# A change to a kernel

A Trainium2 kernel in raw Bass. Each change is traced through the code before it is run; then its result is given, and at the end why.

## The inputs

From the reference program:

~~~python
kernel_name = 'mk_xattn_ffn_d2_seqx_r8_6f5bc6'
~~~

The reference program's inputs, by name, type and shape:

~~~text
x: float32 [4, 256, 256]
ctx_2048: float32 [4, 512, 256]
mask_BxS2_ik0: int32 [4, 512]
L0_xattn_Wq: float32 [256, 256]
L0_xattn_bq: float32 [256]
L0_xattn_Wk: float32 [256, 256]
L0_xattn_bk: float32 [256]
L0_xattn_Wv: float32 [256, 256]
L0_xattn_bv: float32 [256]
L0_xattn_Wo: float32 [256, 256]
L0_xattn_bo: float32 [256]
L0_xattn_ln_gamma: float32 [256]
L0_xattn_ln_beta: float32 [256]
L0_xattn_residual_scale: float32 []
L0_ffn_w_router: float32 [8, 256]
L0_ffn_wg: float32 [8, 640, 256]
L0_ffn_wu: float32 [8, 640, 256]
L0_ffn_wd: float32 [8, 256, 640]
L0_ffn_sg: float32 [2, 640, 256]
L0_ffn_su: float32 [2, 640, 256]
L0_ffn_sd: float32 [2, 256, 640]
L1_xattn_Wq: float32 [256, 256]
L1_xattn_bq: float32 [256]
L1_xattn_Wkv: float32 [256, 512]
L1_xattn_bkv: float32 [512]
L1_xattn_Wp: float32 [256, 256]
L1_xattn_bp: float32 [256]
L1_ffn_Wr: float32 [256, 8]
L1_ffn_Wg: float32 [8, 256, 176]
L1_ffn_Wu: float32 [8, 256, 176]
L1_ffn_Wd: float32 [8, 176, 256]
L1_ffn_Sg: float32 [256, 704]
L1_ffn_Su: float32 [256, 704]
L1_ffn_Sd: float32 [704, 256]
L1_ffn_Wsg: float32 [256, 1]
~~~

## The kernel

This version passes the check below. Parts that the changes do not touch are left out, as marked.

~~~python
import math
from contextlib import ExitStack
import concourse.bass as bass
from concourse import mybir
F32 = mybir.dt.float32
F32R = mybir.dt.float32r
BF16 = mybir.dt.bfloat16
F16 = mybir.dt.float16
I32 = mybir.dt.int32
ALU = mybir.AluOpType
ACT = mybir.ActivationFunctionType
AX = mybir.AxisListType
P = 128
BATCH, SEQ, KEYS, D = 4, 256, 512, 256
H, HD = 16, 16
NT = BATCH * SEQ // P
NK = BATCH * KEYS // P
KT = KEYS // P
QT = SEQ // P
C = D // P
ROW = 32
# ... lines 22 to 27 stand in the diff
EXP_CLIP = math.exp(CLIP)
EXP_FLOOR = math.exp(-CLIP)
TILE = 2 * P
TILES = BATCH * SEQ * 2 // TILE + NE - 1
class FeedForward:
    def __init__(self, name, width, steps, ring, ahead, before, after):
        self.name, self.width, self.steps = name, width, steps
        self.ring, self.ahead, self.before, self.after = ring, ahead, before, after
        self.reach, self.last = ring // steps, NE + before + after - 1
FFN0 = FeedForward("f0", width=128, steps=5, ring=5, ahead=2, before=1, after=1)
# ... lines 38 to 40 left out
for _name, _cols in (("q0", D), ("k0", D), ("v0", D), ("o0", D), ("r0", NE),
                     ("kv1", 2 * D), ("q1", D), ("p1", D), ("r1", NE + 2)):
    WEIGHTS[_name] = (_at, _cols)
    _at += C * _cols
WCOLS = _at
CUT = WEIGHTS["kv1"][0]
ROWS = {n: i * D for i, n in enumerate(("bv0", "bo0", "gamma", "beta", "bq1", "bk1", "bv1", "bp1"))}
def warm_up(pe, bank, lhs, rhs, matmuls=10):
    for _ in range(matmuls):
# ... lines 50 to 52 left out
class Chain:
    def __init__(self, eng, sh):
        self.eng, self.sh = eng, sh
    def __call__(self, ins):
        self.each((ins,))
    def each(self, instructions):
        for ins in instructions:
            self.sh.dve_steps += 1
            ins.then_inc(self.sh.dve_step, 1)
        self.eng.wait_ge(self.sh.dve_step, self.sh.dve_steps)
def setup_block(nc, sh, dram, sem):
    with ExitStack() as ctx:
# ... lines 65 to 76 left out
        with nc.Block() as block:
            @block.sync
            def _(sp):
                sp.dma_start(sh.x[:, :, :], dram["x"]).then_inc(x_in, 16)
                sp.dma_start(weights_raw[:, 0:CUT], dram["weights"][:, 0:CUT]).then_inc(w0_in, 16)
                sp.dma_start(weights_raw[:, CUT:], dram["weights"][:, CUT:]).then_inc(w1_in, 16)
                sp.wait_ge(x_in, 16)
            @block.tensor
            def _(pe):
                pe.wait_ge(pool_set, 2)
                transpose_split_pe(pe, sh, 0, xn, banks)
            @block.scalar
            def _(act):
                act.dma_start(mask_i[:, :], dram["mask"]).then_inc(small_in, 16)
                act.dma_start(sh.rows[:, :], dram["rows"].to_broadcast([P, len(ROWS) * D])).then_inc(small_in, 16)
                act.dma_start(sh.rs[:, :], dram["rs"].to_broadcast([P, 1])).then_inc(small_in, 16)
                act.dma_start(sh.bias_q0[:, :], dram["bq0"]).then_inc(small_in, 16)
                act.dma_start(sh.bias_k0[:, :], dram["bk0"]).then_inc(small_in, 16)
                norm_act(act, sh, 0, rstd)
                transpose_split_act(act, sh, 0, banks)
            @block.gpsimd
            def _(pool):
# ... lines 99 to 118 left out
                pool.tensor_scalar(sh.w_hi[1][:, :], weights_raw[:, CUT:], 1.0, 0.0, ALU.mult, ALU.add).then_inc(w1_split, 1)
                pool.wait_ge(w1_split, 1)
                pool.tensor_tensor(sh.w_lo[1][:, :], weights_raw[:, CUT:], sh.w_hi[1][:, :].bitcast(F32),
                                   ALU.subtract).then_inc(w1_split, 1)
                pool.wait_ge(w1_split, 2)
            @block.vector
            def _(dve):
# ... lines 126 to 128 left out
                for t in range(NT):
                    dve.tensor_scalar(xn[:, t, :], sh.x[:, t, :], aggr[:, t, 0:1], rstd[:, t:t + 1],
                                      ALU.subtract, ALU.mult).then_inc(sh.xn_ready, 1)
# ... lines 132 to 146 left out
def transpose_split_pe(pe, sh, turn, source, banks):
    for n in range(2 * C):
        half, c = n // C, n % C
# ... lines 150 to 153 left out
        last.then_inc(sh.turned, 1)
def transpose_split_act(act, sh, turn, banks):
    for n in range(2 * C):
        half, c = n // C, n % C
        act.wait_ge(sh.turned, 2 * C * turn + n + 1)
        act.activation(sh.xt_hi[:, c, half * 512:(half + 1) * 512], banks[n][:, :], ACT.Copy).then_inc(sh.hi_ready, 1)
def transpose_split_dve(dve, sh, turn, banks):
    for n in range(2 * C):
        half, c = n // C, n % C
        cols = slice(half * 512, (half + 1) * 512)
        dve.wait_ge(sh.hi_ready, 2 * C * turn + n + 1)
        dve.tensor_tensor(sh.xt_lo[:, c, cols], banks[n][:, :], sh.xt_hi[:, c, cols].bitcast(F32),
                          ALU.subtract).then_inc(sh.lo_ready, 1)
# ... lines 167 to 174 left out
def weight(sh, name, c, lo=0, hi=None):
# ... lines 176 to 189 left out
def norm_block(nc, sh, sem, tag, router, experts, dram):
    with ExitStack() as ctx:
        def sb(name, shape, dt=F32):
            return ctx.enter_context(nc.sbuf_tensor(f"{name}_{tag}", shape, dt))
# ... lines 194 to 205 left out
        parts = [sb(f"part{i}", [P, NT, NE]) for i in range(2)]
# ... lines 207 to 214 left out
        with nc.Block() as block:
            @block.sync
            def _(sp):
                experts.load_first(sp, dram)
            @block.gpsimd
            def _(pool):
                experts.split_first(pool)
            @block.tensor
            def _(pe):
                transpose_split_pe(pe, sh, turn, xn, banks)
                pe.wait_ge(sh.hi_ready, 2 * C * (turn + 1))
                pe.wait_ge(sh.lo_ready, 2 * C * (turn + 1))
                for t in range(NT):
                    cols = slice(t * P, (t + 1) * P)
                    last = three_pass(pe, logits[:, t, :],
                                      lambda c: (sh.xt_hi[:, c, cols], sh.xt_lo[:, c, cols]),
                                      lambda c: weight(sh, router, c), start=True, stop=True)
                last.then_inc(logits_ready, 1)
                pe.wait_ge(chosen_ready, 1)
                for shift in range(1, NT + 1):
                    pe.matmul(rank[:, shift:NT + 1, :], sh.all_ones[:, :], chosen[:, 0:NT + 1 - shift, :],
                              start=shift == 1, stop=False, skip_group_check=True)
                pe.matmul(rank[:, 0:NT, :], sh.before_me[:, :], chosen[:, :, :], start=False, stop=True,
                          skip_group_check=True).then_inc(rank_ready, 1)
            @block.scalar
            def _(act):
                norm_act(act, sh, turn, rstd)
                transpose_split_act(act, sh, turn, banks)
                act.wait_ge(asked, 1)
                act.activation(scores[:, :, :], scores[:, :, :], ACT.Exp,
                               scale=-1.0 if router == "r0" else 1.0).then_inc(answered, 1)
                if router == "r1":
                    act.activation(gate[:, :], gate[:, :], ACT.Exp, scale=-1.0).then_inc(answered, 1)
# ... lines 248 to 322 left out
def attention0_block(nc, sh, dram, sem):
    W = QT * P
# ... lines 325 to 327 left out
    flat_parts = {"flat_q": nc.dram_tensor("flat_q_halves", (2, 2, P, W), F32, kind="Internal").ap(),
                  "flat_k": nc.dram_tensor("flat_k_halves", (2, 2, P, KEYS), F32, kind="Internal").ap()}
    with ExitStack() as ctx:
        def sb(name, shape, dt=F32):
            return ctx.enter_context(nc.sbuf_tensor(name, shape, dt))
        ctx_raw = sb("ctx_raw", [P, C, KEYS])
# ... lines 334 to 336 left out
        queries = [sb(f"queries{i}", [P, H // 2, W], F32R) for i in range(2)]
        keys = [sb(f"keys{i}", [P, H // 4, KEYS], F32R) for i in range(2)]
        values = [sb(f"values{i}", [P, KT, H // 2, ROW]) for i in range(2)]
# ... lines 340 to 342 left out
        proj = [ctx.enter_context(nc.psum_tensor(f"proj{i}", [P, 512], F32)) for i in range(2)]
        score = [ctx.enter_context(nc.psum_tensor(f"score0_{i}", [P, 4, W], F32)) for i in range(2)]
        out = [ctx.enter_context(nc.psum_tensor(f"out0_{i}", [P, 512], F32)) for i in range(2)]
        ctx_in, ctx_hi_done, ctx_split, clip_turn = sem("ctx_in"), sem("ctx_hi_done"), sem("ctx_split"), sem("clip_turn")
# ... lines 347 to 352 left out
        with nc.Block() as block:
# ... lines 354 to 411 left out
            def _(pe):
# ... lines 413 to 459 left out
                with pe.Fori(0, BATCH) as b:
                    for g in range(QUADS):
                        group, n = QUADS * b + g, 2 * b + g // 2 + 2
                        batch = (b + 1) % BATCH
# ... lines 464 to 497 left out
            def _(act):
                def high(n, half):
                    for k, (dst, bias, cols) in enumerate(((flat_q, sh.bias_q0, W), (flat_k, sh.bias_k0, KEYS))):
# ... lines 501 to 503 left out
                        act.activation(dst[0][:, :], proj[k][:, 0:cols], ACT.Identity,
                                       bias=bias[:, half:half + 1]).then_inc(proj_hi, 1)
# ... lines 506 to 526 left out
            def _(dve):
# ... lines 528 to 533 left out
                def take_values(half, count):
                    dve.wait_ge(v_done, count)
                    at = ROWS["bv0"] + half * P
                    bias = sh.rows[:, at:at + P].rearrange("p (h d) -> p h d", h=H // 2)
# ... lines 538 to 541 left out
                def finish(group, batch, quad):
                    dve.wait_ge(turn_done, group + 3)
                    turned = proj[1][:, 0:QT * P].rearrange("p (t h d) -> p t h d", t=QT, h=4)
# ... lines 545 to 571 left out
                with dve.Fori(0, BATCH) as b:
                    for g in range(QUADS):
# ... lines 574 to 581 left out
                        batch = b if g else (b + BATCH - 1) % BATCH
# ... lines 583 to 586 left out
def project_block(nc, sh, sem, tag, name):
    with ExitStack() as ctx:
        def sb(n, shape, dt=F32):
            return ctx.enter_context(nc.sbuf_tensor(f"{n}_{tag}", shape, dt))
# ... lines 591 to 597 left out
        with nc.Block() as block:
            if name == "o0":
                @block.sync
                def _(sp):
                    sp.wait_ge(blank_set, 1)
                    own = sh.rows_in.rearrange("b s p d -> (b s p d)").rearrange(
                        "(p b c) -> p b c", p=P, c=2 * D)
                    sp.dma_start(own, blank[:, :].unsqueeze(1).to_broadcast([P, TILES + 3, 2 * D])).then_inc(rows_blank, 16)
                    sp.wait_ge(rows_blank, 16)
            @block.tensor
            def _(pe):
                transpose_split_pe(pe, sh, turn, sh.heads, banks)
                for t in range(NT):
                    if t % 4 == 0:
                        pe.wait_ge(sh.hi_ready, 2 * C * turn + C * (t // 4 + 1))
                        pe.wait_ge(sh.lo_ready, 2 * C * turn + C * (t // 4 + 1))
                    cols = slice(t * P, (t + 1) * P)
                    last = three_pass(pe, outs[t // 2][:, (t % 2) * D:(t % 2 + 1) * D],
                                      lambda c: (sh.xt_hi[:, c, cols], sh.xt_lo[:, c, cols]),
                                      lambda c: weight(sh, name, c), start=True, stop=True)
                    if t % 2:
                        last.then_inc(out_done, 1)
            @block.scalar
            def _(act):
                transpose_split_act(act, sh, turn, banks)
                if name == "o0":
                    norm_act(act, sh, turn, rstd)
                else:
                    act.sem_inc(sh.std_ready, 1)
# ... lines 627 to 654 left out
                def _(pool):
                    pool.memset(blank[:, :], 0.0).then_inc(blank_set, 1)
                    pool.tensor_tensor(sh.x[:, :, :], sh.x[:, :, :], sh.rows[:, ROWS["beta"]:ROWS["beta"] + D].unsqueeze(
                        1).to_broadcast([P, NT, D]), ALU.add).then_inc(beta_added, 1)
# ... lines 659 to 661 left out
        def sb(n, shape, dt=F32):
            return ctx.enter_context(nc.sbuf_tensor(f"{n}_{tag}", shape, dt))
# ... lines 664 to 693 left out
def experts_block(nc, sh, dram, sem, own):
    ffn = own.ffn
    w, K, S, L, tag = ffn.width, ffn.steps, ffn.ring, ffn.ahead, ffn.name
    HALF = NT * P // 2
    TH = NT // 2
# ... lines 699 to 707 left out
    with ExitStack() as ctx:
        def sb(n, shape, dt=F32):
            return ctx.enter_context(nc.sbuf_tensor(f"{n}_{tag}", shape, dt))
# ... lines 711 to 721 left out
        gate = [ctx.enter_context(nc.psum_tensor(f"gate{i}_{tag}", [P, 512], F32)) for i in range(2)]
        up = [ctx.enter_context(nc.psum_tensor(f"up{i}_{tag}", [P, 512], F32)) for i in range(2)]
        y = [ctx.enter_context(nc.psum_tensor(f"y{i}_{tag}", [P, 512], F32)) for i in range(4)]
        pair, turn_bank, row_y = (gate[0], up[0], gate[1]), up[1], (y[2], y[3], y[0])
# ... lines 726 to 739 left out
        def nth(step, it=0):
            return it * (GK // S) + (KA + step) // S
        with nc.Block() as block:
# ... lines 743 to 785 left out
            def _(pool):
                for t in range(NT):
                    for i in range(2):
                        pool.indirect_dma_start(
                            all_in, bass.IndirectOffsetOnAxis(ap=own.place[:, i, t:t + 1], axis=0),
                            own.xn[:, t, :], None).then_inc(rows_sent, 16)
                for i in range(G):
                    pool.wait_ge(rows_stored[i], 16 + 16 * (TILES // G + (i == G - 1)))
                for t in range(NT):
                    for i in range(2):
                        pool.indirect_dma_start(
                            back[i][:, t, :], None, all_out,
                            bass.IndirectOffsetOnAxis(ap=own.place[:, i, t:t + 1], axis=0)).then_inc(fetched[t // TH], 16)
                for half in range(2):
                    pool.wait_ge(fetched[half], 32 * TH)
            @block.tensor
            def _(pe):
# ... lines 803 to 851 left out
                pe.wait_ge(added, TH)
# ... lines 853 to 883 left out
            def _(act):
# ... lines 885 to 904 left out
                with act.Fori(0, TILES // G) as it:
                    for l in range(GK):
                        v, tile = it * GK + l, it * G + l // K
                        act.wait_ge(up_done, v + UA + 1)
                        act.activation(third(silu, l), pair[l % 3][0:w, 0:TILE], ACT.Silu).then_inc(silu_done, 1)
# ... lines 910 to 930 left out
            def _(dve):
                def low(step, s):
                    dve.wait_ge(w_hi_done, step + 1)
                    dve.tensor_tensor(lo[s][:, :], raw[s][:, :], hi[s][:, :].bitcast(F32),
                                      ALU.subtract).then_inc(w_lo_done, 1)
                def rows_hidden_low(l, tick):
                    dve.wait_ge(hi_done, tick + 1)
                    dve.tensor_tensor(third(hid_lo, l), third(hid, l), third(hid_hi, l).bitcast(F32),
                                      ALU.subtract).then_inc(hid_ready, 1)
                def rows_low(i, tile):
                    dve.wait_ge(rows_hi_done, tile + 1)
                    dve.tensor_tensor(rows_lo[i % G][:, :, :].rearrange("p c n -> p (c n)"), turn_bank[:, :],
                                      rows_hi[i % G][:, :, :].rearrange("p c n -> p (c n)").bitcast(F32),
                                      ALU.subtract).then_inc(rows_lo_done, 1)
                def hidden(u, tick, freed):
                    dve.wait_ge(silu_done, tick + 1)
                    dve.tensor_tensor(hid[u % 2][:, :], silu[u % 2][:, :], up[u % 2][0:w, :],
                                      ALU.mult).then_inc(mul_done, 1)
# ... lines 949 to 953 left out
                    dve.tensor_tensor(hid_lo[u % 2][:, :], hid[u % 2][:, :], hid_hi[u % 2][:, :].bitcast(F32),
                                      ALU.subtract).then_inc(hid_ready, 1)
# ... lines 956 to 962 left out
                def mix(half, done):
                    tiles = range(half * TH, (half + 1) * TH)
                    dve.wait_ge(fetched[half], 32 * TH)
                    for i in range(2):
                        for t in tiles:
                            dve.scalar_tensor_tensor(
                                out=sh.x[:, t, :], in0=back[i][:, t, :], scalar=own.share[:, i, t:t + 1],
                                in1=sh.x[:, t, :], op0=ALU.mult, op1=ALU.add).then_inc(mixed, 1)
# ... lines 971 to 981 left out
                dve.sem_inc(y_read, 2)
                with dve.Fori(0, TILES // G) as it:
                    for l in range(GK):
                        v, tile, s = it * GK + l, it * G + l // K, (KA + l + L) % S
                        dve.wait_ge(silu_done, v + UA + 1)
                        dve.tensor_tensor(third(hid, l), third(silu, l), pair[l % 3][0:w, TILE:2 * TILE],
                                          ALU.mult).then_inc(mul_done, 1)
# ... lines 989 to 999 left out
                    if u == UB - 1:
                        mix(0, 0)
                add(0, DA + V + UB - 1)
                mix(1, NT)
                add(1, DA + V + UB)
                dve.wait_ge(added, 2 * NT)
                dve.wait_ge(mixed, 2 * NT)
def keys1_block(nc, sh, dram, sem):
    with ExitStack() as ctx:
# ... lines 1009 to 1023 stand in the diff
        rstd, xn = sb("rstd", [P, NT]), sh.heads
        ints_ready, ints_staged = sem("ints_ready_k1"), sem("ints_staged_k1")
        ctx_in, ctx_hi_done, ctx_split = sem("ctx_in_k1"), sem("ctx_hi_k1"), sem("ctx_split_k1")
# ... lines 1027 to 1035 stand in the diff
                with sp.Fori(0, BATCH + 1) as b:
                    sp.wait_ge(ctx_split, b + 1)
# ... lines 1038 to 1056 stand in the diff
                pe.sem_inc(turned, 1)
                def project(batch):
                    pe.wait_ge(ctx_split, batch + 2)
                    for kt in range(KT):
                        rows = slice(kt * P, (kt + 1) * P)
                        pe.wait_ge(kv_read, batch * KT + kt + 1)
                        three_pass(pe, kv[kt][:, :], lambda c: (ctx_hi[:, c, rows], ctx_lo[:, c, rows]),
                                   lambda c: weight(sh, "kv1", c), start=True, stop=True).then_inc(kv_done, 1)
                transpose_split_pe(pe, sh, 3, xn, kv)
                pe.wait_ge(sh.lo_ready, 4 * 2 * C)
                project(0)
# ... lines 1068 to 1074 stand in the diff
                            hp, kt = 2 * (n % TB) + j // KT, j % KT
                            at = kt * H + 2 * hp
                            last = pe.transpose(turn[n % 2][:, j * P:(j + 1) * P],
                                                (stage, stage_int)[n // TB][:, at:at + 2, :, :].rearrange("p h a d -> p (h a d)"),
                                                sh.ident_bf[:, :])
                        last.then_inc(turned, 1)
            @block.scalar
            def _(act):
                norm_act(act, sh, 3, rstd)
                transpose_split_act(act, sh, 3, kv)
                act.sem_inc(stacked, 2)
                with act.Fori(0, BATCH) as b:
                    act.wait_ge(ints_ready, b + 1)
                    act.wait_ge(turned, b * 2 * TB + 1)
                    act.activation(stage_int[:, :, 0:3, :], scaled[:, :, :].unsqueeze(2).to_broadcast([P, KH, 3, HD]),
                                   ACT.Copy).then_inc(ints_staged, 1)
                    for n in range(2 * TB):
                        act.wait_ge(turned, b * 2 * TB + n + 2)
                        pair = 2 * (n % TB)
                        act.activation((sh.k_stack, sh.ki_stack)[n // TB][:, pair:pair + 2, bass.ds(b * KEYS, KEYS)],
                                       turn[n % 2][:, :].rearrange("p (h k) -> p h k", h=2),
                                       ACT.Copy).then_inc(stacked, 1)
            @block.vector
# ... lines 1098 to 1114 stand in the diff
                        nonlocal n
                        n += 1
                        ins.then_inc(dve_step, 1)
                        dve.wait_ge(dve_step, b * STEPS + n)
                    for kt in range(KT):
                        dve.wait_ge(kv_done, b * KT + kt + 2)
                        dve.tensor_tensor(keys[:, kt * H:(kt + 1) * H, :].rearrange("p h d -> p (h d)"),
                                          kv[kt][:, 0:D], sh.rows[:, ROWS["bk1"]:ROWS["bk1"] + D], ALU.add)
                        dve.tensor_tensor(values[:, b * KT + kt, :], kv[kt][:, D:2 * D],
                                          sh.rows[:, ROWS["bv1"]:ROWS["bv1"] + D], ALU.add).then_inc(kv_read, 1)
                    dve.wait_ge(kv_read, KT + (b + 1) * KT)
# ... lines 1126 to 1160 stand in the diff
            return ctx.enter_context(nc.sbuf_tensor(f"{n}_q1", shape, dt))
# ... lines 1162 to 1172 stand in the diff
                    cols = slice(t * P, (t + 1) * P)
                    last = three_pass(pe, bank[t // 2][:, (t % 2) * D:(t % 2 + 1) * D],
                                      lambda c: (sh.xt_hi[:, c, cols], sh.xt_lo[:, c, cols]),
                                      lambda c: weight(sh, "q1", c), start=True, stop=True)
                    if t % 2:
                        last.then_inc(q_done, 1)
                for n in range(TH // 16):
                    pe.wait_ge(staged, n // (TH // 32) + 1)
# ... lines 1181 to 1187 stand in the diff
                    last.then_inc(turned, 1)
            @block.scalar
            def _(act):
                for n in range(TH // 16):
                    act.wait_ge(turned, n + 1)
# ... lines 1193 to 1198 stand in the diff
                def take(t):
                    dve.wait_ge(q_done, t // 2 + 1)
# ... lines 1201 to 1207 stand in the diff
                    scale = sh.q_scale[:, own, 0]
                    step(dve.tensor_reduce(scale, queries[:, own, :], AX.X, ALU.max, apply_absolute_value=True))
                    step(dve.tensor_scalar(scale, scale, 1.0 / 127.0, 1e-8, ALU.mult, ALU.max))
# ... lines 1211 to 1217 stand in the diff
                    step(dve.tensor_scalar(now, now, MAGIC, -MAGIC, ALU.add, ALU.add))
                    step(dve.tensor_tensor(now, now, scale.unsqueeze(2).to_broadcast([P, TH // 2, HD]), ALU.mult))
                    step(dve.tensor_copy(parts[:, :, 0, :], now))
                    step(dve.tensor_tensor(now, now, parts[:, :, 0, :], ALU.subtract))
                    step(dve.tensor_copy(parts[:, :, 1, :], now))
                    step(dve.tensor_tensor(parts[:, :, 2, :], now, parts[:, :, 1, :], ALU.subtract))
                step(dve.tensor_scalar(sh.q_scale_neg[:, :, 0], sh.q_scale[:, :, 0], -1.0, None, ALU.mult))
def attention1_block(nc, sh, sem):
    PAIRS, HALF = H // 2, NT // 2
    GROUPS = 2 * PAIRS
    CHUNKS = NK
    UNITS = HALF * NK * P // 512
    STEPS = GROUPS * CHUNKS
# ... lines 1231 to 1234 left out
    with ExitStack() as ctx:
        def sb(n, shape, dt=F32):
            return ctx.enter_context(nc.sbuf_tensor(f"{n}_a1", shape, dt))
# ... lines 1238 to 1242 left out
        top, shift, rest = (sb(n, [P, HALF, 2]) for n in ("top", "shift", "rest"))
        v_sums = sb("v_sums", [P, 2, 2, H, HD], F16)
        v_pairs = exps[EXPS - 1][:, :, :].bitcast(F16).rearrange("p a (m i h d) -> p (a m) i h d", m=2, i=2, h=H)
# ... lines 1246 to 1252 left out
        sums_done, pv_done, out_taken, heads_done, scaled = (
            sem(f"{n}_a1") for n in ("sums_done", "pv_done", "out_taken", "heads_done", "scaled"))
# ... lines 1255 to 1257 left out
        for step in range(STEPS):
# ... lines 1259 to 1275 left out
        with nc.Block() as block:
# ... lines 1277 to 1378 left out
            def _(pool):
                def set_shift(group):
                    p, half = pair_half(group)
                    rows = slice(half * HALF, (half + 1) * HALF)
                    stage = sh.q_stage[:, :, :, :].rearrange("p (t h) a d -> p t h a d", h=H)[
# ... lines 1384 to 1388 left out
                    pool.tensor_tensor(shift[:, :, :], top[:, :, :], scale, ALU.mult).then_inc(shift_set, 1)
                    pool.wait_ge(shift_set, 6 * group + 1)
                    pool.tensor_scalar(shift[:, :, :], shift[:, :, :], 1.0, LN255, ALU.mult, ALU.add).then_inc(shift_set, 1)
                    pool.wait_ge(shift_set, 6 * group + 2)
                    pool.tensor_copy(stage[:, :, :, 0, :], over(shift)).then_inc(shift_set, 1)
                    pool.wait_ge(shift_set, 6 * group + 3)
                    pool.tensor_tensor(rest[:, :, :], shift[:, :, :], stage[:, :, :, 0, 0], ALU.subtract).then_inc(shift_set, 1)
                    pool.wait_ge(shift_set, 6 * group + 4)
                    pool.tensor_copy(stage[:, :, :, 1, :], over(rest)).then_inc(shift_set, 1)
                    pool.wait_ge(shift_set, 6 * group + 5)
                    pool.tensor_tensor(stage[:, :, :, 2, :], over(rest), stage[:, :, :, 1, :],
                                       ALU.subtract).then_inc(shift_set, 1)
                    pool.wait_ge(shift_set, 6 * group + 6)
                def scale_heads(group):
                    p, half = pair_half(group)
                    pool.wait_ge(heads_done, group + 1)
                    own = sh.heads[:, half * HALF:(half + 1) * HALF, p * 2 * HD:(p + 1) * 2 * HD]
                    pool.tensor_tensor(own, own, sh.v_scale[:, p * 2 * HD:(p + 1) * 2 * HD].unsqueeze(1).to_broadcast(
                        [P, HALF, 2 * HD]), ALU.mult).then_inc(scaled, 1)
# ... lines 1408 to 1411 left out
                pool.memset(sum_col[:, HD:HD + 1], 1.0).then_inc(init, 1)
                v_four = sh.v_int[:, :, :, 0:HD].rearrange("p (m s i) h d -> p m s i h d", s=2, i=2)
                for i in range(2):
                    pool.tensor_tensor(v_pairs[:, :, i, :, :], v_four[:, :, 0, i, :, :], v_four[:, :, 1, i, :, :],
                                       ALU.subtract).then_inc(init, 1)
# ... lines 1417 to 1423 left out
                for step in range(STEPS):
# ... lines 1425 to 1427 left out
                    pool.tensor_scalar(rounded[step % ROUNDED][:, :, :], exps[step % EXPS][:, :, :], 1.0,
                                       -SHIFT if step // 2 % 2 else SHIFT, ALU.mult, ALU.add).then_inc(round_done, 1)
# ... lines 1430 to 1434 left out
                pool.wait_ge(scaled, GROUPS)
            @block.scalar
            def _(act):
                act.wait_ge(init, 8)
                for step in range(STEPS + TAKE_AT + 1):
                    group, c = step // CHUNKS, step % CHUNKS
                    if step < STEPS:
                        if step >= EXPS:
                            act.wait_ge(sums_done, 2 * ((step - EXPS) // 2) + 2)
                            act.wait_ge(round_done, step - EXPS + 1)
                        for h in range(2):
                            act.wait_ge(score_done, 2 * step + h + 1)
                            act.activation(exps[step % EXPS][:, h, :], score[(2 * step + h) % SCORES][:, :], ACT.Exp,
                                           scale=sh.k_scale[:, c, 2 * (group % PAIRS) + h:2 * (group % PAIRS) + h + 1]
                                           ).then_inc(exp_done, 1)
                    if c == TAKE_AT and group >= 1:
                        act.wait_ge(pv_done, group * CHUNKS // 2)
                        if group >= 2:
                            act.wait_ge(look_done, place["out", group - 2] + 1)
                        act.activation(taken[:, :], out[:, :], ACT.Copy).then_inc(out_taken, 1)
            @block.vector
            def _(dve):
                def reduce(n):
# ... lines 1458 to 1461 left out
                    if n % UNITS == UNITS - 1:
# ... lines 1463 to 1466 left out
                        dve.tensor_reduce(top[:, :, :], most[group % 2][:, :, :, :], AX.X, ALU.max).then_inc(top_done, 1)
# ... lines 1468 to 1474 left out
                def finish(group):
# ... lines 1476 to 1478 left out
                    dve.reciprocal(recip[:, :, :], got[:, :, :, HD]).then_inc(recip_done, 1)
                    dve.wait_ge(recip_done, group + 1)
                    own = sh.heads[:, half * HALF:(half + 1) * HALF, p * 2 * HD:(p + 1) * 2 * HD].rearrange(
                        "p t (h d) -> p t h d", h=2)
                    dve.tensor_tensor(own, got[:, :, :, 0:HD], recip[:, :, :].unsqueeze(3).to_broadcast(
                        [P, HALF, 2, HD]), ALU.mult).then_inc(look_read, 1)
                    dve.wait_ge(look_read, at + 1)
                    dve.sem_inc(heads_done, 1)
# ... lines 1487 to 1498 left out
                dve.wait_ge(scaled, GROUPS)
# ... lines 1500 to 1503 left out
        def _(sp):
            sp.dma_start(out, sh.x[:, :, :]).then_inc(stored, 16)
            sp.wait_ge(stored, 16)
def build_program(nc, dram, out):
    with ExitStack() as ctx:
        def sb(name, shape, dt=F32):
            return ctx.enter_context(nc.sbuf_tensor(name, shape, dt))
        def sem(name):
            return ctx.enter_context(nc.semaphore(name))
        sh = Shared()
        sh.dve_step, sh.dve_steps = sem("dve_step"), 0
        sh.std_asked, sh.std_ready, sh.xn_ready, sh.turned, sh.hi_ready, sh.lo_ready = (
            sem(n) for n in ("std_asked", "std_ready", "xn_ready", "xn_turned", "hi_ready", "lo_ready"))
        sh.x, sh.heads = sb("x", [P, NT, D]), sb("heads", [P, NT, D])
        w1_hi, w1_lo = sb("w1_hi", [P, WCOLS - CUT], F32R), sb("w1_lo", [P, WCOLS - CUT], F32R)
        sh.xt_hi, sh.xt_lo = sb("xt_hi", [P, C, NT * P], F32R), sb("xt_lo", [P, C, NT * P], F32R)
        sh.rows, sh.rs, sh.rs_bo = sb("rows", [P, len(ROWS) * D]), sb("rs", [P, 1]), sb("rs_bo", [P, D])
        sh.bq1_scaled = sb("bq1_scaled", [P, D])
        sh.bias_q0, sh.bias_k0 = sb("bias_q0", [P, C]), sb("bias_k0", [P, C])
        sh.exp_max, sh.exp_min = sb("exp_max", [P, NK, 1]), sb("exp_min", [P, 1])
        sh.ident, sh.ident_bf, sh.ident_half = sb("ident", [P, P]), sb("ident_bf", [P, P], BF16), sb("ident_half", [P, P], F16)
        sh.priority = sb("priority", [P, NE])
        sh.before_me, sh.all_ones = sb("before_me", [P, P], BF16), sb("all_ones", [P, P], BF16)
        sh.tile_no = sb("tile_no", [P, TILES])
        sh.rows_in = nc.dram_tensor("expert_rows_in", (TILES + 3, TILE // P, P, D), F32, kind="Internal").ap()
        sh.rows_out = nc.dram_tensor("expert_rows_out", (TILES + 1, TILE // P, P, D), F32, kind="Internal").ap()
        with ExitStack() as first:
            w0_hi = first.enter_context(nc.sbuf_tensor("w0_hi", [P, CUT], F32R))
            w0_lo = first.enter_context(nc.sbuf_tensor("w0_lo", [P, CUT], F32R))
            sh.w_hi, sh.w_lo = (w0_hi, w1_hi), (w0_lo, w1_lo)
            setup_block(nc, sh, dram, sem)
            attention0_block(nc, sh, dram, sem)
            project_block(nc, sh, sem, "o0", "o0")
            experts = Experts(nc, first, sem, FFN0)
            norm_block(nc, sh, sem, "n1", "r0", experts, dram)
            experts_block(nc, sh, dram, sem, experts)
        with ExitStack() as second:
            def sb2(name, shape, dt=F32):
                return second.enter_context(nc.sbuf_tensor(name, shape, dt))
# ... lines 1543 to 1553 stand in the diff
            experts = Experts(nc, last, sem, FFN1)
            norm_block(nc, sh, sem, "n3", "r1", experts, dram)
            experts_block(nc, sh, dram, sem, experts)
        store_block(nc, sh, out, sem)
def _chunked(np, w):
    return w.reshape(C, P, -1).transpose(1, 0, 2).reshape(P, -1)
def _slots(np, gate, up, down, width):
    n = -(-gate.shape[1] // width)
    n += n % FFN1.steps if width * n != gate.shape[1] else 0
    more = n * width - gate.shape[1]
    gate, up, down = np.pad(gate, ((0, 0), (0, more))), np.pad(up, ((0, 0), (0, more))), np.pad(down, ((0, more), (0, 0)))
    gu = np.stack([gate, up]).reshape(2, C, P, n, width).transpose(3, 2, 0, 1, 4).reshape(n, P, 2 * C * width)
    return gu, down.reshape(n, width, D)
def _layout(np, a):
    T = {"x": a["x"].reshape(BATCH * SEQ, D)}
    T["ctx"] = a["ctx_2048"].transpose(0, 2, 1).reshape(BATCH, C, P, KEYS).transpose(0, 2, 1, 3)
    T["mask"] = a["mask_BxS2_ik0"].reshape(NK, P).T
    r1 = np.zeros((D, NE + 2), a["L1_ffn_Wr"].dtype)
    r1[:, :NE], r1[:, NE:NE + 1] = a["L1_ffn_Wr"], a["L1_ffn_Wsg"]
    parts = {
# ... lines 1574 to 1577 left out
    T["weights"] = np.concatenate([_chunked(np, parts[n]) for n in WEIGHTS], axis=1)
# ... lines 1579 to 1591 left out
def kernel(**inputs):
# ... lines 1593 to 1597 left out
    dram = {k: nc.dram_tensor(f"in_{k}", v.shape, mybir.dt.from_np(v.dtype), kind="ExternalInput").ap()
            for k, v in arrays.items()}
    dram["x"] = dram["x"].rearrange("(t p) d -> p t d", p=P)
    dram["flat_q"] = nc.dram_tensor("flat_q_parts", (2, P, SEQ), F32, kind="Internal").ap()
    dram["flat_k"] = nc.dram_tensor("flat_k_parts", (2, P, KEYS), F32, kind="Internal").ap()
# ... lines 1603 to 1606 left out
~~~

## The check

Each version is built for the chip and then run in the instruction-level simulator with its race detector on. The run must end, and the outputs must be finite and agree with the reference within bounds. A version can fail by a data race, a semaphore race, a deadlock, NaN or inf, wrong values, a read of memory that it has not written, or a refusal by the build. The simulator fills memory that was never written with NaN and refuses most reads of bytes that still belong to an earlier tile. The race detector takes semaphore waits and drains, with what follows from them, as order. Queue order serves between TensorE's matmuls and transposes, except in the row-tile case below; on another engine it does not order a compute instruction's write after an earlier compute instruction's read, whatever the distance. It also counts as data races, when nothing orders them, two engines on one PSUM bank and 32-partition quadrant, reads included; two matmuls from different row tiles of one tiling mode into one bank and quadrant; and two Pool instructions in which different Q7 cores both read or both write the same 16 partitions, the cores being counted from each operand's start partition. A wait on an engine's compute instruction covers its earlier compute instructions. Most reads of SBUF or PSUM bytes last written under another tensor's name are refused, padding included.

## Change 1, to the kernel above

~~~diff
--- before.py
+++ after.py
@@ -22,6 +22,7 @@
 EPS = 1e-5
 SHIFT = 1280.0
 MAGIC = 1.5 * 2.0 ** 23
+V_SHIFT = 1536.0
 LN255 = 5.541263545158426
 NE = 8
 CLIP = 50.0
@@ -1009,15 +1010,14 @@
         def sb(n, shape, dt=F32):
             return ctx.enter_context(nc.sbuf_tensor(f"{n}_k1", shape, dt))
         KH = KT * H
-        ctx_raw = sb("ctx_raw", [P, C, KEYS])
         ctx_hi, ctx_lo = sb("ctx_hi", [P, C, KEYS], F32R), sb("ctx_lo", [P, C, KEYS], F32R)
-        keys, scaled, parts = sb("keys", [P, KH, HD]), sb("scaled", [P, KH, HD]), sb("parts", [P, KH, HD])
+        room = sh.q_stack[:, :, :].rearrange("p a n -> p (a n)").bitcast(F32).rearrange("p (i n) -> p i n", i=4)
+        ctx_raw = room[:, 0, :].rearrange("p (c n) -> p c n", c=C)
+        keys, scaled, parts = (room[:, i, :].rearrange("p (h d) -> p h d", d=HD) for i in range(1, 4))
+        stage, stage_int = sh.q_stage[:, 0:KH, :, :], sh.q_stage[:, KH:2 * KH, :, :]
         scale, inverse = sb("scale", [P, KH]), sb("inverse", [P, KH])
-        stage, stage_int = sb("stage", [P, KH, 4, HD], BF16), sb("stage_int", [P, KH, 4, HD], BF16)
         rest = sb("rest", [P, KH])
-        values = sb("values", [P, NK, D])
-        v_most, v_all = sb("v_most", [P, D]), sb("v_all", [P, D])
-        v_inverse = v_most
+        values = sh.values
         kv = [ctx.enter_context(nc.psum_tensor(f"kv{i}", [P, 2 * D], F32)) for i in range(KT)]
         turn = [ctx.enter_context(nc.psum_tensor(f"turn{i}_k1", [P, 8 * P], BF16)) for i in range(2)]
         stats, aggr = sb("stats", [P, NT, 6]), sb("aggr", [P, NT, 2])
@@ -1027,9 +1027,9 @@
         kv_done, kv_read, dve_step = sem("kv_done"), sem("kv_read"), sem("dve_step_k1")
         stage_set = sem("stage_set")
         stage_done, turned, stacked = sem("stage_done_k1"), sem("turned_k1"), sem("stacked_k1")
-        v_asked, v_answered, pool_turn = sem("v_asked"), sem("v_answered"), sem("pool_turn_k1")
+        inverse_ready, parts_set = sem("inverse_ready"), sem("parts_set")
         TB = H // 4
-        STEPS = 14
+        STEPS = 10
         with nc.Block() as block:
             @block.sync
             def _(sp):
@@ -1038,19 +1038,38 @@
                     sp.dma_start(ctx_raw[:, :, :], dram["ctx"][b % BATCH]).then_inc(ctx_in, 16)
             @block.gpsimd
             def _(pool):
+                def thrice(tile):
+                    return tile[:, :].unsqueeze(2).to_broadcast([P, KH, 3])
+                def inverse_parts(batch):
+                    pool.wait_ge(inverse_ready, batch + 1)
+                    pool.wait_ge(turned, batch * 2 * TB + 1)
+                    pool.tensor_copy(stage_int[:, :, 3, 0:3], thrice(inverse)).then_inc(parts_set, 1)
+                    pool.wait_ge(parts_set, 4 * batch + 5)
+                    pool.tensor_tensor(rest[:, :], inverse[:, :], stage_int[:, :, 3, 0], ALU.subtract).then_inc(parts_set, 1)
+                    pool.wait_ge(parts_set, 4 * batch + 6)
+                    pool.tensor_copy(stage_int[:, :, 3, 3:6], thrice(rest)).then_inc(parts_set, 1)
+                    pool.wait_ge(parts_set, 4 * batch + 7)
+                    pool.tensor_tensor(stage_int[:, :, 3, 6:9], thrice(rest), stage_int[:, :, 3, 3:6],
+                                       ALU.subtract).then_inc(parts_set, 1)
                 pool.sem_inc(ctx_split, 1)
-                with pool.Fori(0, BATCH + 1) as b:
-                    pool.wait_ge(ctx_in, 16 * b + 16)
-                    pool.wait_ge(kv_done, KT * b + 1)
-                    pool.sem_inc(pool_turn, 1)
+                pool.sem_inc(parts_set, 4)
+                pool.memset(stage[:, :, 3, :], 0.0).then_inc(stage_set, 1)
+                pool.memset(stage_int[:, :, 3, :], 0.0).then_inc(stage_set, 1)
+                pool.wait_ge(stage_set, 2)
+                for batch in range(BATCH + 1):
+                    pool.wait_ge(ctx_in, 16 * batch + 16)
+                    pool.wait_ge(kv_done, KT * batch + 1)
                     pool.tensor_scalar(ctx_hi[:, :, :], ctx_raw[:, :, :], 1.0, 0.0, ALU.mult,
                                        ALU.add).then_inc(ctx_hi_done, 1)
-                    pool.wait_ge(ctx_hi_done, b + 1)
+                    pool.wait_ge(ctx_hi_done, batch + 1)
                     pool.tensor_tensor(ctx_lo[:, :, :], ctx_raw[:, :, :], ctx_hi[:, :, :].bitcast(F32),
                                        ALU.subtract).then_inc(ctx_split, 1)
-                pool.wait_ge(v_asked, 1)
-                pool.partition_all_reduce(v_all[:, :], v_most[:, :], P, bass.bass_isa.ReduceOp.max).then_inc(
-                    v_answered, 1)
+                    if batch:
+                        inverse_parts(batch - 1)
+                    else:
+                        pool.memset(sh.v_int[:, :, :, HD:], 0.0).then_inc(stage_set, 1)
+                pool.wait_ge(stage_set, 3)
+                pool.wait_ge(parts_set, 4 * BATCH + 4)
             @block.tensor
             def _(pe):
                 pe.sem_inc(kv_done, 1)
@@ -1068,7 +1087,8 @@
                 with pe.Fori(0, BATCH) as b:
                     project(b + 1)
                     pe.wait_ge(stage_done, b + 1)
-                    pe.wait_ge(ints_staged, b + 1)
+                    pe.wait_ge(ints_staged, b + 2)
+                    pe.wait_ge(parts_set, 4 * b + 8)
                     for n in range(2 * TB):
                         pe.wait_ge(stacked, b * 2 * TB + n + 1)
                         for j in range(2 * KT):
@@ -1098,17 +1118,13 @@
             def _(dve):
                 def over(tile):
                     return tile[:, :].unsqueeze(2).to_broadcast([P, KH, HD])
+                dve.sem_inc(ints_staged, 1)
+                dve.sem_inc(kv_read, KT)
                 norm_dve(dve, Chain(dve, sh), sh, 3, sh.x, stats, aggr, rstd)
                 for t in range(NT):
                     dve.tensor_scalar(xn[:, t, :], sh.x[:, t, :], aggr[:, t, 0:1], rstd[:, t:t + 1],
                                       ALU.subtract, ALU.mult).then_inc(sh.xn_ready, 1)
                 transpose_split_dve(dve, sh, 3, kv)
-                dve.memset(stage[:, :, 3, :], 0.0).then_inc(stage_set, 1)
-                dve.memset(stage_int[:, :, 3, :], 0.0).then_inc(stage_set, 1)
-                dve.memset(sh.v_int[:, :, :, HD:], 0.0).then_inc(stage_set, 1)
-                dve.wait_ge(stage_set, 3)
-                dve.sem_inc(ints_staged, 1)
-                dve.sem_inc(kv_read, KT)
                 with dve.Fori(0, BATCH) as b:
                     n = 0
                     def step(ins):
@@ -1126,35 +1142,23 @@
                     dve.wait_ge(ints_staged, b + 1)
                     step(dve.tensor_reduce(scale[:, :], keys[:, :, :], AX.X, ALU.max, apply_absolute_value=True))
                     step(dve.tensor_scalar(scale[:, :], scale[:, :], 1.0 / 127.0, 1e-8, ALU.mult, ALU.max))
+                    dve.wait_ge(parts_set, 4 * b + 4)
                     step(dve.reciprocal(inverse[:, :], scale[:, :]))
+                    dve.sem_inc(inverse_ready, 1)
                     step(dve.tensor_tensor(scaled[:, :, :], keys[:, :, :], over(inverse), ALU.mult))
                     step(dve.tensor_scalar(scaled[:, :, :], scaled[:, :, :], MAGIC, -MAGIC, ALU.add, ALU.add))
                     dve.sem_inc(ints_ready, 1)
                     dve.tensor_copy(sh.k_scale[:, bass.ds(b * KT, KT), :], scale[:, :].rearrange("p (k h) -> p k h", k=KT))
                     step(dve.tensor_tensor(keys[:, :, :], scaled[:, :, :], over(scale), ALU.mult))
                     dve.wait_ge(turned, b * 2 * TB + 1)
-                    def thrice(tile):
-                        return tile[:, :].unsqueeze(2).to_broadcast([P, KH, 3])
-                    step(dve.tensor_copy(stage_int[:, :, 3, 0:3], thrice(inverse)))
-                    step(dve.tensor_tensor(rest[:, :], inverse[:, :], stage_int[:, :, 3, 0], ALU.subtract))
-                    step(dve.tensor_copy(stage_int[:, :, 3, 3:6], thrice(rest)))
-                    step(dve.tensor_tensor(stage_int[:, :, 3, 6:9], thrice(rest), stage_int[:, :, 3, 3:6], ALU.subtract))
                     step(dve.tensor_copy(stage[:, :, 0, :], keys[:, :, :]))
                     step(dve.tensor_tensor(parts[:, :, :], keys[:, :, :], stage[:, :, 0, :], ALU.subtract))
                     step(dve.tensor_copy(stage[:, :, 1, :], parts[:, :, :]))
                     step(dve.tensor_tensor(stage[:, :, 2, :], parts[:, :, :], stage[:, :, 1, :], ALU.subtract))
                     assert n == STEPS
                     dve.sem_inc(stage_done, 1)
-                vstep = Chain(dve, sh)
-                dve.tensor_reduce(v_most[:, :], values[:, :, :].rearrange("p k j -> p j k"), AX.X, ALU.max,
-                                  apply_absolute_value=True).then_inc(v_asked, 1)
-                dve.wait_ge(v_answered, 1)
-                vstep(dve.tensor_scalar(sh.v_scale[:, :], v_all[:, :], 1.0 / 127.0, 1e-8, ALU.mult, ALU.max))
-                vstep(dve.reciprocal(v_inverse[:, :], sh.v_scale[:, :]))
-                vstep(dve.tensor_tensor(values[:, :, :], values[:, :, :],
-                                        v_inverse[:, :].unsqueeze(1).to_broadcast([P, NK, D]), ALU.mult))
-                vstep(dve.tensor_scalar(sh.v_int[:, :, :, 0:HD], values[:, :, :].rearrange("p k (h d) -> p k h d", h=H),
-                                        MAGIC, -MAGIC, ALU.add, ALU.add))
+                Chain(dve, sh)(dve.tensor_reduce(sh.v_most[:, :], values[:, :, :].rearrange("p k j -> p j k"), AX.X, ALU.max,
+                                                 apply_absolute_value=True))
 def queries1_block(nc, sh, sem):
     with ExitStack() as ctx:
         def sb(n, shape, dt=F32):
@@ -1162,11 +1166,31 @@
         TH = NT * H
         queries = sh.heads[:, :, :].rearrange("p t (h d) -> p (t h) d", h=H)
         inverse = sb("inverse", [P, TH])
-        stage = sb("stage", [P, TH, 4, HD], BF16)
+        stage = sb("stage", [P, TH // 2, 4, HD], BF16)
         bank = [ctx.enter_context(nc.psum_tensor(f"q_bank{i}", [P, 512], F32)) for i in range(4)]
         turn = [ctx.enter_context(nc.psum_tensor(f"turn{i}_q1", [P, 8 * P], BF16)) for i in range(2)]
         q_done, staged, turned, stacked = sem("q_done"), sem("staged_q1"), sem("turned_q1"), sem("stacked_q1")
+        v_scale_step, v_inverse_ready, v_scaled, v_offset, v_ready = (
+            sem(n) for n in ("v_scale_step", "v_inverse_ready", "v_scaled", "v_offset", "v_ready"))
+        v_shift, pads_set = sb("v_shift", [P, 2]), sem("pads_set")
+        v_inverse = sh.v_most
         with nc.Block() as block:
+            @block.gpsimd
+            def _(pool):
+                pool.partition_all_reduce(sh.v_all[:, :], sh.v_most[:, :], P, bass.bass_isa.ReduceOp.max).then_inc(
+                    v_scale_step, 1)
+                pool.wait_ge(v_scale_step, 1)
+                pool.tensor_scalar(sh.v_scale[:, :], sh.v_all[:, :], 1.0 / 127.0, 1e-8, ALU.mult,
+                                   ALU.max).then_inc(v_scale_step, 1)
+                for i, offset in enumerate((V_SHIFT, -V_SHIFT)):
+                    pool.memset(v_shift[:, i:i + 1], offset).then_inc(pads_set, 1)
+                pool.wait_ge(v_inverse_ready, 1)
+                for i in range(KT):
+                    own = sh.values[:, i * BATCH:(i + 1) * BATCH, :]
+                    pool.tensor_tensor(own, own, v_inverse[:, :].unsqueeze(1).to_broadcast([P, BATCH, D]),
+                                       ALU.mult).then_inc(v_scaled, 1)
+                pool.memset(sh.q_stage[:, :, 3, :], 0.0).then_inc(pads_set, 1)
+                pool.wait_ge(pads_set, 3)
             @block.tensor
             def _(pe):
                 for t in range(NT):
@@ -1181,7 +1205,7 @@
                     if n >= 2:
                         pe.wait_ge(stacked, n - 1)
                     for j in range(8):
-                        pair = 8 * n + j
+                        pair = 8 * (n % (TH // 32)) + j
                         last = pe.transpose(turn[n % 2][:, j * P:(j + 1) * P],
                                             stage[:, 2 * pair:2 * pair + 2, :, :].rearrange("p h a d -> p (h a d)"),
                                             sh.ident_bf[:, :])
@@ -1193,6 +1217,16 @@
                     act.activation(sh.q_stack[:, 8 * n:8 * n + 8, :],
                                    turn[n % 2][:, :].rearrange("p (h k) -> p h k", h=8),
                                    ACT.Copy).then_inc(stacked, 1)
+                    if n == TH // 32 - 1:
+                        act.wait_ge(pads_set, 2)
+                        for i in range(KT):
+                            own = sh.v_int[:, i * BATCH:(i + 1) * BATCH, :, 0:HD]
+                            act.wait_ge(v_scaled, i + 1)
+                            act.activation(own, sh.values[:, i * BATCH:(i + 1) * BATCH, :].rearrange(
+                                "p k (h d) -> p k h d", h=H), ACT.Identity, bias=v_shift[:, 0:1]).then_inc(v_offset, 1)
+                            act.wait_ge(v_offset, i + 1)
+                            act.activation(own, own, ACT.Identity, bias=v_shift[:, 1:2]).then_inc(v_ready, 1)
+                act.wait_ge(v_ready, KT)
             @block.vector
             def _(dve):
                 step = Chain(dve, sh)
@@ -1201,7 +1235,9 @@
                     return dve.scalar_tensor_tensor(
                         out=sh.heads[:, t, :], in0=bank[t // 2][:, (t % 2) * D:(t % 2 + 1) * D], scalar=HD ** -0.5,
                         in1=sh.bq1_scaled[:, :], op0=ALU.mult, op1=ALU.add)
-                step.each((dve.memset(stage[:, :, 3, :], 0.0), dve.memset(sh.q_stage[:, :, 3, :], 0.0)))
+                step(dve.memset(stage[:, :, 3, :], 0.0))
+                dve.wait_ge(v_scale_step, 2)
+                dve.reciprocal(v_inverse[:, :], sh.v_scale[:, :]).then_inc(v_inverse_ready, 1)
                 for half in range(2):
                     step.each(take(t) for t in range(half * NT // 2, (half + 1) * NT // 2))
                     own = slice(half * TH // 2, (half + 1) * TH // 2)
@@ -1211,7 +1247,9 @@
                     step(dve.reciprocal(inverse[:, own], scale))
                     step(dve.tensor_tensor(queries[:, own, :], queries[:, own, :],
                                            inverse[:, own].unsqueeze(2).to_broadcast([P, TH // 2, HD]), ALU.mult))
-                    step.each(dve.tensor_scalar(stage[:, own, part, :], queries[:, own, :], MAGIC, -MAGIC,
+                    if half:
+                        dve.wait_ge(turned, TH // 32)
+                    step.each(dve.tensor_scalar(stage[:, :, part, :], queries[:, own, :], MAGIC, -MAGIC,
                                                 ALU.add, ALU.add) for part in range(3))
                     dve.sem_inc(staged, 1)
                     now, parts = queries[:, own, :], sh.q_stage[:, own, :, :]
@@ -1543,11 +1581,13 @@
             sh.k_stack, sh.ki_stack = (sb2(n, [P, H // 2, NK * P], BF16) for n in ("k_stack", "ki_stack"))
             sh.v_int, sh.v_scale = sb2("v_int", [P, NK, H, ROW], F16), sb2("v_scale", [P, D])
             sh.k_scale = sb2("k_scale", [P, NK, H])
-            keys1_block(nc, sh, dram, sem)
             sh.q_stack = sb2("q_stack", [P, NT * H // 2, P], BF16)
             sh.q_stage = sb2("q_stage", [P, NT * H, 4, HD], BF16)
             sh.q_scale, sh.q_scale_neg = sb2("q_scale", [P, NT * H, 1]), sb2("q_scale_neg", [P, NT * H, 1])
-            queries1_block(nc, sh, sem)
+            with nc.sbuf_tensor("values", [P, NK, D], F32) as sh.values, \
+                    nc.sbuf_tensor("v_most", [P, D], F32) as sh.v_most, nc.sbuf_tensor("v_all", [P, D], F32) as sh.v_all:
+                keys1_block(nc, sh, dram, sem)
+                queries1_block(nc, sh, sem)
             attention1_block(nc, sh, sem)
         project_block(nc, sh, sem, "p1", "p1")
         with ExitStack() as last:
~~~

### Trace

1. Hunks in order.
   - Constant `V_SHIFT` = 1536.
   - keys1: `ctx_raw`, `keys`, `scaled`, `parts` become fp32 views of `sh.q_stack`. `stage`, `stage_int` become halves of `sh.q_stage`. `values` becomes `sh.values`, and the private v tiles go.
   - Semaphores `inverse_ready`, `parts_set` come in; `v_asked`, `v_answered`, `pool_turn` go. `STEPS` is 10.
   - Pool: unrolled loop, pad memsets, and `inverse_parts`, which writes `stage_int[..3, 0:9]`.
   - PE: waits `ints_staged` b+2 and `parts_set` 4b+8.
   - DVE: two `sem_inc` move up, memsets and four steps leave, value quantisation leaves.
   - queries1: `stage` halved, Pool block added, ACT rounds V to fp16, DVE waits `turned`.
   - build: allocations move and scopes change.

2. Do the views fit? `q_stack` holds 64*128 bf16 = 16384 B = 4096 fp32, cut in four of 1024. `ctx_raw` needs 2*512 = 1024, and `keys` needs 64*16 = 1024. `q_stage` has 128 rows, and KH = 64, so 0:64 and 64:128 are disjoint. Every byte is written and read under the names `q_stack` and `q_stage`: `ctx_raw` by DMA before Pool reads it, `keys`, `scaled` and `parts` by DVE before use. Shapes and names agree.

3. SBUF sum in bytes per partition.
   - Persistent tiles: x, heads 16384; w1 pair 2*2068*4 = 16544; xt pair 16384; rows 8192; rs 4; rs_bo and bq1_scaled 2048; biases 16; exp 68; idents 1024; priority 32; before_me and all_ones 512; tile_no 15*4 = 60. Total 61268.
   - Second scope: k_stack and ki_stack 65536, v_int 16384, v_scale and k_scale 2048, q_stack 16384, q_stage 16384, q scales 1024, values 16384, v_most and v_all 2048. Running total 197460.
   - keys1 adds 8192 + 768 + 288 = 206708. queries1 adds 8192 + 512 + 8 = 206172.
   
   The Trainium skill's SBUF page gives about 208 KiB usable, 212992 B. In keys1, the larger of the two, about 6 KiB stays free, beyond small padding.

4. Does `kv_read` raised early let PE overwrite banks that ACT or DVE still read? `dve.sem_inc(kv_read, KT)` now precedes `transpose_split_dve(dve, sh, 3, kv)`. PE runs `pe.wait_ge(sh.lo_ready, 4 * 2 * C)` = 16 before `project(0)`. The last DVE increment of turn 3 brings 4*3+3+1 = 16, and each DVE subtract waits on ACT's `hi_ready`. That wait covers both readers. `ints_staged` starts at 1 from DVE, and ACT adds only after `ints_ready`, so DVE's wait for 1 has one source. PE's b+2 is 2 at b=0 and 5 at b=3; ACT brings 1+4 = 5. Reachable.

5. `parts_set` by hand. It starts at 4. Batch 0: copy gives 5, wait 5; subtract 6, wait 6; copy 7, wait 7; last 8. PE at b=0 waits 8. DVE at b=1 waits 4*1+4 = 8 before rewriting `inverse`. Batch 3: 17, 18, 19, 20; PE waits 20, Pool's end waits 4*4+4 = 20. Could the next batch's copy overtake the previous last subtract, which Pool does not itself await? Pool first needs `turned` >= 8*(batch+1)+1, PE's full set of transposes, which followed 4b+8. That also orders `rest` and the reuse of part 3. ACT writes 0:3 of `stage_int` and Pool writes index 3, different bytes.

6. Can the Pool order deadlock? Batch 0 needs kv_done 1, given by PE's `sem_inc`. Batch 1 needs 5, after `project(0)`; it splits, `ctx_split` = 3, then waits `inverse_ready` 1, which DVE gives using kv_done 2..5 and `parts_set` 4. PE's `project(1)` needs `ctx_split` 3, already there, since the split stands before `inverse_parts(0)`. Last trip: Pool batch 4 needs kv_done 17 from `project(3)`, splits to `ctx_split` 6; `project(4)` waits 6 and `kv_read` 17..20, DVE batch 3 supplying 4+16 = 20. `inverse_parts(3)` waits `turned` 25, three rounds of 8 plus 1. No cycle appears.

7. DVE step count: reduce, scale, reciprocal, mult, round, keys product, and four `stage` steps make 10, equal to `STEPS`. `inverse_ready` is raised after the chained wait on the reciprocal, so Pool reads a finished `inverse`. Pad memsets: Pool waits `stage_set` 2 before touching `stage_int`, and PE's `parts_set` wait covers the earlier `stage` memset. `v_int` pads: `stage_set` 3 awaited at the end.

8. queries1 V path. Who writes `v_most`? DVE in keys1, chained before the block ends. Pool reduces, waits 1, writes `v_scale` (2). DVE waits 2, so overwriting `v_most` with the reciprocal follows Pool's read of it. Pool waits `v_inverse_ready`, then scales 4 slices of 4 rows: 0:4, 4:8, 8:12, 12:16 of NK = 16. ACT waits `v_scaled` i+1, then `v_offset` i+1 before rereading its own fp16 output; the end waits `v_ready` 4. Biases follow `pads_set` 2, whose third increment is a later Pool memset; Pool's two `v_shift` memsets precede it. All operands are SBUF, legal for Pool.

9. Does fp16 rounding give integers? Values within ±127 plus 1536 lie in 1409..1663, where fp16 spacing is 1. Subtracting 1536 is exact. The fp32 add first rounds at about 6e-5, so only near-ties can differ from the old `MAGIC` form: a few dozen of 524288 elements by one level, each spread over 2048 keys. Small, though not nil for bounds.

10. Halved `stage` reuse. n = 0..3 reads pairs 0..31 with `staged` 1; n = 4..7 uses 8*(n%4)+j, again 0..31, rows up to 63, with `staged` 2. DVE half 1 waits `turned` >= TH//32 = 4, i.e. n=3 transposed. PE n=3 needs `stacked` 2, from ACT n=0,1, which precede ACT's V work at n=3. ACT's V waits depend on Pool and on DVE's reciprocal, which stands before the first half, so no loop closes. Pool's `q_stage[..3]` memset is disjoint from DVE's parts 0..2 and ends under `pads_set` 3.

11. Weighing. The riskiest new access is DVE's second-half write of `stage` over rows PE transposes; `dve.wait_ge(turned, TH // 32)` closes it. The early `kv_read` is closed by `lo_ready` 16. Residual risk: the semaphore total (names +5, total not formable), the space margin, and near-tie rounding. The forecast is a pass.

Verdict before the run: it passes the check (chance of passing: 86 in 100).

### Result

The version passed the check. It also gave the right result on a Trainium2 chip.

## Why change 1 passed

A near version was refused by the build:

~~~text
AssertionError: tensor_tensor on nc.gpsimd: abs_max with in0 dt.float32, in1 dt.float32 and out dt.float32 has no Pool-engine datapath: with a floating-point out the Pool engine runs only pow, or add, subtract and mult on floating-point inputs (neuron-cc: NCC_IBIR766 "the Pool engine only supports pow/add/subtract/mult for float TensorTensor", or NCC_IXCG966 / NCC_IXCG083 when in0 is a 32- or 64-bit integer); use nc.vector.tensor_tensor
  line 1593, in build_program: keys1_block(nc, sh, dram, sem)
  line 1039, in keys1_block: @block.gpsimd
  line 1076, in _: values_most(batch - 1)
[cut]
~~~

From that version to this one (the hunks that bear on the fault; 4 others are left out):

~~~diff
--- before.py
+++ after.py
@@ -1052,15 +1052,8 @@
                     pool.tensor_tensor(stage_int[:, :, 3, 6:9], thrice(rest), stage_int[:, :, 3, 3:6],
                                        ALU.subtract).then_inc(parts_set, 1)
-                def values_most(batch):
-                    pool.wait_ge(kv_read, KT + (batch + 1) * KT)
-                    for kt in range(KT):
-                        pool.wait_ge(most_step, batch * KT + kt + 1)
-                        pool.tensor_tensor(sh.v_most[:, :], sh.v_most[:, :], values[:, batch * KT + kt, :],
-                                           ALU.abs_max).then_inc(most_step, 1)
                 pool.sem_inc(ctx_split, 1)
                 pool.sem_inc(parts_set, 4)
                 pool.memset(stage[:, :, 3, :], 0.0).then_inc(stage_set, 1)
                 pool.memset(stage_int[:, :, 3, :], 0.0).then_inc(stage_set, 1)
-                pool.memset(sh.v_most[:, :], 0.0).then_inc(most_step, 1)
                 pool.wait_ge(stage_set, 2)
                 for batch in range(BATCH + 1):
@@ -1074,9 +1067,8 @@
                     if batch:
                         inverse_parts(batch - 1)
-                        values_most(batch - 1)
                     else:
                         pool.memset(sh.v_int[:, :, :, HD:], 0.0).then_inc(stage_set, 1)
                 pool.wait_ge(stage_set, 3)
-                pool.wait_ge(most_step, 1 + BATCH * KT)
+                pool.wait_ge(parts_set, 4 * BATCH + 4)
             @block.tensor
             def _(pe):
@@ -1166,4 +1158,6 @@
                     assert n == STEPS
                     dve.sem_inc(stage_done, 1)
+                Chain(dve, sh)(dve.tensor_reduce(sh.v_most[:, :], values[:, :, :].rearrange("p k j -> p j k"), AX.X, ALU.max,
+                                                 apply_absolute_value=True))
 def queries1_block(nc, sh, sem):
     with ExitStack() as ctx:
~~~

The likeliest break is the maximum of |V|, which the near version moved to Pool and this change leaves on the Vector engine, while V's quantisation was spread over Pool and ACT.

The near version computed it on Pool with `pool.tensor_tensor(sh.v_most[:, :], sh.v_most[:, :], values[:, batch * KT + kt, :], ALU.abs_max)`, called as `values_most(batch - 1)`. The build refused that call. By the message, a Pool `tensor_tensor` with floating-point output runs only pow, or add, subtract and mult on floating-point inputs. The rule comes from the message.

The passing version takes the maximum on the Vector engine: `dve.tensor_reduce(sh.v_most[:, :], ... ALU.max, apply_absolute_value=True)`, wrapped in `Chain`, whose wait ends it inside keys1. Pool's `partition_all_reduce` in queries1 therefore reads finished bytes of `sh.v_most`. Each `tensor_tensor` that the change puts on Pool uses only `ALU.subtract` or `ALU.mult`. Pool's `ALU.max` stands in a `tensor_scalar`, which this message does not cover and which built.

The refusal came before any simulation, so the near run tests no ordering. In the passing code `dve.wait_ge(turned, TH // 32)` holds back the reuse of `stage` until four groups are transposed; its absence was not run.

The trace in hindsight. Steps 4 to 8 and 10 carry the ordering. Recounted, `parts_set` ends at 20, `project(4)` meets `kv_read` 17 to 20, and `turned` 4 covers n = 0 to 3.

Step 8's "All operands are SBUF, legal for Pool" tests memory only. The operation, which is where the near version fell, was never examined.

The result settles step 11's doubts for this version: the semaphore total and the space sufficed. It also settles step 9's rounding, which stayed within the bounds; its "few dozen" elements is an estimate that no run shows.

To carry over. When elementwise work moves from the Vector engine to Pool, check the ALU operation together with instruction kind and dtypes, not only that operands lie in SBUF. A float `tensor_tensor` with `abs_max` is refused there.
